# A change to a kernel

A Trainium2 kernel in Tile. Each change is traced through the code before it is run; then its result is given, and at the end why.

## The inputs

From the reference program:

~~~python
kernel_name = 'mk_conv_preact_d2_conv_nchw512_8a238e'
~~~

The reference program's inputs, by name, type and shape:

~~~text
x: float32 [8, 512, 32, 32]
L0_conv_cv1_w: float32 [512, 512, 1, 1]
L0_conv_cv1_bn: float32 [4, 512]
L0_conv_cv2_w: float32 [512, 1024, 1, 1]
L0_conv_cv2_bn: float32 [4, 512]
L0_conv_m_cv1_w: float32 [2, 256, 256, 3, 3]
L0_conv_m_cv1_bn: float32 [2, 4, 256]
L0_conv_m_qkv_w: float32 [2, 768, 256, 1, 1]
L0_conv_m_rw: float32 [2, 1, 4, 64, 1, 32]
L0_conv_m_rh: float32 [2, 1, 4, 64, 32, 1]
L0_conv_m_cv2_w: float32 [2, 256, 256, 1, 1]
L0_conv_m_cv2_bn: float32 [2, 4, 256]
L1_conv_conv: float32 [512, 512, 1, 1]
L1_conv_S: float32 [512, 16]
L1_conv_T: float32 [512, 16]
~~~

## The kernel

This version passes the check below.

~~~python
from contextlib import ExitStack
import concourse.bass as bass
import concourse.tile as tile
from concourse import mybir
from concourse.bass import ts
from concourse.masks import make_identity
from concourse._compat import with_exitstack
F32 = mybir.dt.float32
AF = mybir.ActivationFunctionType
ALU = mybir.AluOpType
AX = mybir.AxisListType
PSUM = bass.MemoryType.PSUM
IN_ORDER = mybir.DependencyInfo(mybir.DependencyClass.NoSync, mybir.DependencyReason.DATA)
P = 128
NB = 8
CT = 4
IT = 2
F = 32
HW = F * F
HALF = 512
NBLK = 2
HD = 64
NG = 16
KT = 8
NGR = 17
BN_CV1, BN_CV2, BN_M1, BN_M2, BN_ALL = 0, 4, 8, 12, 16
@with_exitstack
def conv_preact_kernel(ctx: ExitStack, tc: tile.TileContext, x, cv1, cv2, mcv1, qkv, mcv2, bn, rw, rh, conv, s_in, t_in, out):
    nc = tc.nc
    stt = nc.vector.scalar_tensor_tensor
    def pool(name, bufs, **kw):
        return ctx.enter_context(tc.tile_pool(name=name, bufs=bufs, **kw))
    const = pool("const", 1)
    dram = pool("dram", 1, space=bass.MemoryType.DRAM)
    small = pool("small", 2)
    qp = pool("qp", 2)
    kp_ = pool("kvp", 3)
    stp = pool("stp", 10)
    one = pool("one", 1)
    wp = pool("wp", 4)
    gx = pool("gx", 4)
    wm = pool("wm", 1)
    gy = pool("gy", 4)
    gr = pool("gr", 2)
    tp = pool("tp", 3)
    wt = pool("wt", 3)
    ps_m = pool("ps_m", 1, space=PSUM)
    ps_o = pool("ps_o", 1, space=PSUM)
    ps_f = pool("ps_f", 5, space=PSUM)
    def pair(p, tag, name):
        return p.tile([P, 2, HALF], F32, tag=tag, name=name)
    def bank(name):
        return ps_f.tile([P, HALF], F32, tag="bank", name=name)
    def half_tile(name):
        return tp.tile([P, HALF], F32, tag="t", name=name)
    def flat(t):
        return t.rearrange("p a b -> p (a b)")
    def load(dst, src):
        nc.sync.dma_start(out=dst, in_=src)
    def weights(name, shape, src):
        t = wp.tile([P, *shape], F32, tag="w", name=name)
        load(t, src)
        return t
    bn_sb = const.tile([P, 4, BN_ALL], F32, name="bn_sb")
    s_sb = const.tile([P, 2, CT, NG], F32, name="s_sb")
    rw_sb = const.tile([P, NBLK, IT, F], F32, name="rw_sb")
    rh_sb = const.tile([P, NBLK, IT, F], F32, name="rh_sb")
    w_m1 = [[dram.tile([P, IT, IT, 3, P], F32, name=f"w_m1_{i}_{r}") for r in range(6)] for i in range(NBLK)]
    w_l1 = [dram.tile([P, CT, 256], F32, name=f"w_l1_{c}") for c in range(2)]
    r_dram = [dram.tile([P, IT, HW], F32, name=f"r_{i}") for i in range(NBLK)]
    y_dram = [[dram.tile([P, IT, HW], F32, name=f"y_{n}_{j}") for j in range(4)] for n in range(NB)]
    x2_dram = [dram.tile([P, 2, CT, HALF], F32, name=f"x2_{n}") for n in range(NB)]
    ident = const.tile([P, P], F32, name="ident")
    make_identity(nc, ident)
    ones = const.tile([P, P], F32, name="ones")
    nc.gpsimd.memset(ones, 1.0)
    mhalf = const.tile([P, BN_ALL], F32, name="mhalf")
    nc.gpsimd.memset(mhalf, -0.5)
    gmat = const.tile([P, P], F32, name="gmat")
    nc.gpsimd.memset(gmat, 1.0 / 16.0)
    g3 = gmat.rearrange("p (g e) -> p g e", e=16)
    nc.gpsimd.affine_select(out=g3, in_=g3, pattern=[[-16, 8], [0, 16]], compare_op=ALU.is_ge, fill=0.0, base=0, channel_multiplier=1)
    nc.gpsimd.affine_select(out=g3, in_=g3, pattern=[[16, 8], [0, 16]], compare_op=ALU.is_ge, fill=0.0, base=15, channel_multiplier=-1)
    ybuf = const.tile([P, IT, F + 4, F], F32, name="ybuf")
    nc.vector.memset(ybuf, 0.0)
    planes = [const.tile([P, NGR, F + 2], F32, name=f"plane{j}") for j in range(4)]
    for t in planes:
        nc.gpsimd.memset(t, 0.0)
    plane_count = [0]
    def y_rows(c, h):
        return ybuf[:, c, 1 + 16 * h : 17 + 16 * h].rearrange("p r x -> p (r x)")
    bn_s = const.tile([P, BN_ALL], F32, name="bn_s")
    bn_b = const.tile([P, BN_ALL], F32, name="bn_b")
    def bn_silu(dst, src, col):
        nc.scalar.activation(dst, src, AF.Silu, bias=bn_b[:, col : col + 1], scale=bn_s[:, col : col + 1])
    class GroupNorm:
        def __init__(self, name):
            self.name = name
            self.st = small.tile([P, CT, 2, 6], F32, tag="st", bufs=3, name=f"st_{name}")
        def stats(self, k, h, src):
            nc.vector.bn_stats(self.st[:, k, h], src)
        def mean(self):
            self.mv = small.tile([P, CT, 2], F32, tag="mv", name=f"mv_{self.name}")
            for k in range(CT):
                nc.vector.bn_aggr(self.mv[:, k], self.st[:, k].rearrange("p h s -> p (h s)"))
            ps = bank(f"gm_{self.name}")
            nc.tensor.matmul(ps[:, :CT], gmat, self.mv[:, :, 0], start=True, stop=True)
            self.gm = small.tile([P, CT], F32, tag="gm", name=f"gms_{self.name}")
            nc.vector.tensor_copy(self.gm, ps[:, :CT])
            self.d = small.tile([P, CT], F32, tag="gd", name=f"gd_{self.name}")
            nc.vector.tensor_tensor(self.d, self.mv[:, :, 0], self.gm, ALU.subtract)
            nc.vector.tensor_tensor(self.d, self.d, self.d, ALU.mult)
            nc.vector.tensor_tensor(self.d, self.d, self.mv[:, :, 1], ALU.add)
        def var(self):
            ps = bank(f"gv_{self.name}")
            nc.tensor.matmul(ps[:, :CT], gmat, self.d, start=True, stop=True)
            v = small.tile([P, CT], F32, tag="gv", name=f"gvs_{self.name}")
            nc.vector.tensor_scalar_add(v, ps[:, :CT], 1e-5)
            self.rstd = small.tile([P, CT], F32, tag="gr", bufs=3, name=f"gr_{self.name}")
            nc.gpsimd.tensor_tensor(self.rstd, v, mhalf[:, :CT], ALU.pow)
            self.off = small.tile([P, CT], F32, tag="go", bufs=3, name=f"go_{self.name}")
            stt(self.off, self.gm, -1.0, self.rstd, ALU.mult, ALU.mult)
        def apply(self, k, dst, src):
            nc.scalar.activation(dst, src, AF.Identity, bias=self.off[:, k : k + 1], scale=self.rstd[:, k : k + 1])
    class Whole(float):
        pass
    def accumulate(ps, terms):
        for n, (w, moving) in enumerate(terms):
            nc.tensor.matmul(ps, w, moving, start=(n == 0), stop=(n == len(terms) - 1))
            if n % 2 and n < len(terms) - 1:
                yield 1.72
        return Whole(1.72)
    turn = []
    def in_turn(instruction):
        if turn:
            tc.add_manual_dep(instruction.ins, turn.pop().ins.name, IN_ORDER, reason="order of VectorE")
        turn.append(instruction)
    def act_turn(instruction):
        if act_last:
            tc.add_manual_dep(instruction.ins, act_last.pop().ins.name, IN_ORDER, reason="order of ScalarE")
        act_last.append(instruction)
    act_last = []
    def pe_turn(instruction):
        if pe_last:
            tc.add_manual_dep(instruction.ins, pe_last.pop().ins.name, IN_ORDER, reason="order of TensorE")
        pe_last.append(instruction)
    pe_last = []
    class Spread:
        def __init__(self, ops, delay, gap):
            self.ops, self.done = ops, 0
            for n in range(len(ops)):
                clock.at(delay + gap * n, lambda n=n: self.upto(n + 1))
        def upto(self, n):
            while self.done < n:
                self.done += 1
                in_turn(self.ops[self.done - 1]())
    class Image:
        def __init__(self, n):
            self.n = n
        def load_x(self, h):
            tiles = []
            for kp in range(2):
                t = pair(gx, "gx", f"x_{self.n}_{h}_{kp}")
                load(t, x[self.n, kp, :, :, ts(h, HALF)])
                tiles.append(t)
            return tiles
        def measure_x(self):
            self.gn0 = GroupNorm(f"a{self.n}")
            for h in range(2):
                for kp, t in enumerate(self.load_x(h)):
                    for k in range(2):
                        self.gn0.stats(2 * kp + k, h, t[:, k])
        def norm_x(self, tiles, k=None):
            for k in range(CT) if k is None else (k,):
                t = tiles[k // 2][:, k % 2]
                self.gn0.apply(k, t, t)
        def conv1(self, h, tiles, order=(1, 0)):
            n = self.n
            for cp in order:
                w = weights(f"w_cv1_{n}_{h}_{cp}", (CT, 256), cv1[cp])
                for co in range(IT):
                    ps = bank(f"cv1_{n}_{cp}_{co}_{h}")
                    us = yield from accumulate(ps, [(w[:, k, ts(co, P)], tiles[k // 2][:, k % 2]) for k in range(CT)])
                    t = half_tile(f"y0_{n}_{cp}_{co}_{h}")
                    bn_silu(t, ps, BN_CV1 + IT * cp + co)
                    load(y_dram[n][cp][:, co, ts(h, HALF)], t)
                    yield us
        def load_y(self):
            assert self.halves == 2
            for c in range(IT):
                load(ybuf[:, c, 1 : F + 1].rearrange("p r x -> p (r x)"), y_dram[self.n][1][:, c])
        def transform(self, i, delay, gap):
            name = f"{self.n}_{i}"
            groups = ybuf.rearrange("p c r x -> p (c r x)").rearrange("p (g r x) -> p g r x", r=4, x=F)
            d = self.d = [groups[:, 0:NGR, r] for r in range(4)] + [groups[:, 1 : NGR + 1, r] for r in range(2)]
            tt = nc.vector.tensor_tensor
            t = self.t = {}
            def temp(nm):
                t[nm] = wt.tile([P, NGR, F], F32, tag="wt", name=f"{nm}_{name}")
                return t[nm]
            def plane(r):
                plane_count[0] += 1
                t[r] = planes[plane_count[0] % 4]
                return t[r][:, :, 1 : F + 1]
            self.inputs = Spread(
                [
                    lambda: stt(temp("a"), d[2], -4.0, d[4], ALU.mult, ALU.add),
                    lambda: stt(temp("b"), d[1], -4.0, d[3], ALU.mult, ALU.add),
                    lambda: tt(plane(1), t["a"], t["b"], ALU.add),
                    lambda: tt(plane(2), t["a"], t["b"], ALU.subtract),
                    lambda: tt(temp("a2"), d[4], d[2], ALU.subtract),
                    lambda: tt(temp("b2"), d[3], d[1], ALU.subtract),
                    lambda: stt(plane(3), t["b2"], 2.0, t["a2"], ALU.mult, ALU.add),
                    lambda: stt(plane(4), t["b2"], -2.0, t["a2"], ALU.mult, ALU.add),
                ],
                delay,
                gap,
            )
        def conv3(self, i):
            n = self.n
            name = f"{n}_{i}"
            self.inputs.upto(3)
            t, d = self.t, self.d
            def plane():
                plane_count[0] += 1
                return planes[plane_count[0] % 4]
            def inner(u):
                return u[:, :, 1 : F + 1]
            def product(r, u):
                w = weights(f"w_m1_{name}_{r}", (IT, IT, 3, P), w_m1[i][r])
                ps = bank(f"m1_{name}_{r}")
                terms = [(c, dx) for c in range(IT) for dx in range(3)]
                for co in range(IT):
                    for j, (c, dx) in enumerate(terms):
                        nc.tensor.matmul(
                            ps[:, ts(co, 256)].rearrange("p (t x) -> p t x", x=F),
                            w[:, co, c, dx],
                            u[:, 9 * c : 9 * c + 8, dx : dx + F],
                            start=(j == 0),
                            stop=(j == len(terms) - 1),
                        )
                        if j % 3 == 2 and (co, j) != (1, 5):
                            yield 1.33
                self.ps = ps
            z = self.z = qp.tile([P, IT, HW], F32, tag="z", bufs=1, name=f"z_{name}")
            y4 = z.rearrange("p c (t j x) -> p (c t) j x", j=4, x=F)
            y = [y4[:, :, j] for j in range(4)]
            def tx(ap):
                return ap.rearrange("p (g x) -> p g x", x=F)
            mm, ss, dd = (pair(wm, q, f"{q}_{name}") for q in ("mm", "ss", "dd"))
            yield from product(1, t[1])
            nc.scalar.copy(mm[:, 0], self.ps)
            yield 1.33
            self.inputs.upto(4)
            yield from product(2, t[2])
            self.inputs.upto(8)
            a, b = t["a2"], t["b2"]
            nc.vector.tensor_tensor(ss[:, 0], mm[:, 0], self.ps, ALU.add)
            nc.vector.tensor_tensor(dd[:, 0], mm[:, 0], self.ps, ALU.subtract)
            u0, u5 = plane(), plane()
            nc.gpsimd.tensor_tensor(inner(u0), d[0], d[2], ALU.subtract)
            nc.gpsimd.tensor_tensor(inner(u5), d[5], d[3], ALU.subtract)
            in_turn(stt(inner(u0), inner(u0), 4.0, a, ALU.mult, ALU.add))
            in_turn(stt(inner(u5), b, -4.0, inner(u5), ALU.mult, ALU.add))
            yield 1.33
            yield from product(3, t[3])
            nc.scalar.copy(mm[:, 1], self.ps)
            yield 1.33
            yield from product(4, t[4])
            nc.vector.tensor_tensor(ss[:, 1], mm[:, 1], self.ps, ALU.add)
            nc.vector.tensor_tensor(dd[:, 1], mm[:, 1], self.ps, ALU.subtract)
            sums = Spread(
                [
                    lambda: stt(y[2], tx(ss[:, 1]), 4.0, tx(ss[:, 0]), ALU.mult, ALU.add),
                    lambda: nc.vector.tensor_tensor(ss[:, 0], ss[:, 0], ss[:, 1], ALU.add),
                    lambda: stt(y[1], tx(dd[:, 1]), 2.0, tx(dd[:, 0]), ALU.mult, ALU.add),
                    lambda: stt(dd[:, 0], dd[:, 1], 8.0, dd[:, 0], ALU.mult, ALU.add),
                ],
                1.0,
                1.3,
            )
            yield 1.33
            yield from product(0, u0)
            sums.upto(2)
            nc.vector.tensor_tensor(y[0], tx(self.ps), tx(ss[:, 0]), ALU.add)
            yield 1.33
            yield from product(5, u5)
            sums.upto(4)
            nc.vector.tensor_tensor(y[3], tx(self.ps), tx(dd[:, 0]), ALU.add)
            for co in range(IT):
                bn_silu(z[:, co], z[:, co], BN_M1 + IT * i + co)
            yield 1.33
        def project(self, i):
            name = f"{self.n}_{i}"
            z = self.z
            self.q = qp.tile([P, IT, HW], F32, tag="q", name=f"q_{name}")
            self.k, self.v = [], []
            w = weights(f"w_qkv_{name}", (IT, 768), qkv[i])
            for hp in range(IT):
                k = kp_.tile([P, HW], F32, tag="k", name=f"k_{name}_{hp}")
                v = kp_.tile([P, KT, P], F32, tag="v", name=f"v_{name}_{hp}")
                self.k.append(k)
                self.v.append(v)
                load(k, r_dram[i][:, hp])
                for sel in (1, 0):
                    for h in range(2):
                        ps = bank(f"qk_{name}_{hp}_{sel}_{h}")
                        us = yield from accumulate(
                            ps, [(w[:, c, ts(IT * sel + hp, P)], z[:, c, ts(h, HALF)]) for c in range(IT)]
                        )
                        if sel == 0:
                            nc.scalar.mul(self.q[:, hp, ts(h, HALF)], ps, HD**-0.5)
                        else:
                            dst = k[:, ts(h, HALF)]
                            nc.vector.tensor_tensor(dst, ps, dst, ALU.add)
                        yield us
                for j4 in range(2):
                    ps = bank(f"v_{name}_{hp}_{j4}")
                    for j in range(4):
                        for c in range(IT):
                            nc.tensor.matmul(
                                ps[:, ts(j, P)],
                                z[:, c, ts(4 * j4 + j, P)],
                                w[:, c, 512 + P * hp : 512 + P * hp + P],
                                start=(c == 0),
                                stop=(c == IT - 1),
                            )
                    nc.scalar.copy(v[:, 4 * j4 : 4 * j4 + 4].rearrange("p j c -> p (j c)"), ps)
                    yield 0.89
        def conv_m2(self, i):
            n = self.n
            name = f"{n}_{i}"
            w = weights(f"w_m2_{name}", (IT, 256), mcv2[i])
            q = self.q
            for h in range(2):
                res = pair(gr, "gr", f"res_{name}_{h}")
                load(res, y_dram[n][1 + i][:, :, ts(h, HALF)])
                for co in range(IT):
                    ps = bank(f"m2_{name}_{co}_{h}")
                    us = yield from accumulate(ps, [(w[:, c, ts(co, P)], q[:, c, ts(h, HALF)]) for c in range(IT)])
                    t = half_tile(f"m2s_{name}_{co}_{h}")
                    bn_silu(t, ps, BN_M2 + IT * i + co)
                    dst = y_rows(co, h) if i == 0 else res[:, co]
                    nc.vector.tensor_tensor(dst, res[:, co], t, ALU.add)
                    load(y_dram[n][2 + i][:, co, ts(h, HALF)], dst)
                    yield us
        def load_ys(self, h):
            tiles = []
            for j in range(4):
                t = pair(gy, "gy", f"y_{self.n}_{h}_{j}")
                load(t, y_dram[self.n][j][:, :, ts(h, HALF)])
                tiles.append(t)
            return tiles
        def conv2(self, h, ys):
            n = self.n
            if h == 0:
                self.gn1 = GroupNorm(f"b{n}")
            for cp in range(2):
                res = pair(gr, "gr", f"xr_{n}_{h}_{cp}")
                load(res, x[n, cp, :, :, ts(h, HALF)])
                for c in range(2):
                    co = 2 * cp + c
                    w = weights(f"w_cv2_{n}_{h}_{co}", (2 * CT, P), cv2[co])
                    ps = bank(f"cv2_{n}_{h}_{co}")
                    us = yield from accumulate(ps, [(w[:, k], ys[k // 2][:, k % 2]) for k in range(2 * CT)])
                    t = half_tile(f"cv2s_{n}_{h}_{co}")
                    bn_silu(t, ps, BN_CV2 + co)
                    nc.vector.tensor_tensor(res[:, c], res[:, c], t, ALU.add)
                    self.gn1.stats(co, h, res[:, c])
                    if c == 0:
                        yield us
                load(x2_dram[n][:, h, 2 * cp : 2 * cp + 2], res)
                yield us
        def load_x2(self, h):
            tiles = []
            for kp in range(2):
                t = pair(gy, "gy", f"x2_{self.n}_{h}_{kp}")
                load(t, x2_dram[self.n][:, h, 2 * kp : 2 * kp + 2])
                tiles.append(t)
            return tiles
        def norm_x2(self, tiles, k):
            t = tiles[k // 2][:, k % 2]
            self.gn1.apply(k, t, t)
        def last(self, h, xn):
            n = self.n
            for cp in range(2):
                res = pair(gr, "gr", f"x2r_{n}_{h}_{cp}")
                load(res, x2_dram[n][:, h, 2 * cp : 2 * cp + 2])
                w = weights(f"w_l1_{n}_{h}_{cp}", (CT, 256), w_l1[cp])
                for c in range(2):
                    ps = bank(f"l1_{n}_{h}_{2 * cp + c}")
                    us = yield from accumulate(ps, [(w[:, k, ts(c, P)], xn[k // 2][:, k % 2]) for k in range(CT)])
                    nc.vector.tensor_tensor(res[:, c], ps, res[:, c], ALU.add)
                    if c == 0:
                        yield us
                load(out[n, cp, :, :, ts(h, HALF)], res)
                yield us
    class Unit:
        def __init__(self, im, i, hp, half):
            self.name = f"{im.n}_{i}_{hp}_{half}"
            self.im, self.hp, self.half = im, hp, half
            self.st, self.mx = [], None
        def begin(self):
            self.q, self.k, self.v = self.im.q, self.im.k[self.hp], self.im.v[self.hp]
        def logits(self, t):
            if t == 0:
                self.begin()
            lg = [bank(f"lg_{self.name}_{t}_{h}") for h in range(2)]
            for h in range(2):
                r = slice(HD * h, HD * h + HD)
                pe_turn(
                    nc.tensor.matmul(
                        lg[h], self.k[r, ts(t, P)], self.q[r, self.hp, ts(self.half, HALF)], start=True, stop=True
                    )
                )
            st = pair(stp, "st", f"st_{self.name}_{t}")
            self.st.append(st)
            for h in range(2):
                act_turn(nc.scalar.copy(st[:, h], lg[h]))
            if t == 1:
                self.mx = pair(one, "mx", f"mx_{self.name}")
            for h in range(2 if t else 0):
                so_far = self.st[0] if t == 1 else self.mx
                in_turn(nc.vector.tensor_tensor(self.mx[:, h], so_far[:, h], lg[h], ALU.max))
        def top(self):
            self.nm = small.tile([P, 2, 4], F32, tag="nm", name=f"nm_{self.name}")
            for h in range(2):
                mt = bank(f"mt_{self.name}_{h}").rearrange("p (c i) -> p c i", i=P)
                for c in range(4):
                    pe_turn(nc.tensor.transpose(mt[:, c], self.mx[:, h, ts(c, P)], ident))
                nc.vector.tensor_reduce(self.nm[:, h], mt, AX.X, ALU.max, negate=True)
        def spread(self):
            self.mb = pair(ps_m, "mb", f"mb_{self.name}")
            for h in range(2):
                for c in range(4):
                    pe_turn(
                        nc.tensor.transpose(self.mb[:, h, ts(c, P)], self.nm[:, h, c : c + 1].to_broadcast([P, P]), ident)
                    )
        def soften(self, t):
            st = flat(self.st[t])
            in_turn(nc.vector.tensor_tensor(st, st, flat(self.mb), ALU.add))
        def exponent(self, t):
            st = flat(self.st[t])
            act_turn(nc.scalar.activation(st, st, AF.Exp))
            if t == 1:
                self.acc = pair(one, "acc", f"sum_{self.name}")
            for j in range(4 if t else 0):
                part = slice(256 * j, 256 * j + 256)
                so_far = self.st[0] if t == 1 else self.acc
                nc.gpsimd.tensor_tensor(flat(self.acc)[:, part], flat(so_far)[:, part], st[:, part], ALU.add)
        def values(self, t):
            if t == 0:
                self.po = ps_o.tile([P, HALF], F32, tag="po", name=f"po_{self.name}")
            for h in range(2):
                pe_turn(
                    nc.tensor.matmul(
                        self.po[HD * h : HD * h + HD],
                        self.v[:, t, ts(h, HD)],
                        self.st[t][:, h],
                        start=(t == 0),
                        stop=(t == KT - 1),
                    )
                )
        def finish(self):
            den = bank(f"den_{self.name}")
            for h in range(2):
                pe_turn(
                    nc.tensor.matmul(den[HD * h : HD * h + HD], ones[:, :HD], self.acc[:, h], start=True, stop=True)
                )
            self.rb = half_tile(f"rb_{self.name}")
            nc.scalar.copy(self.rb, den)
        def divide(self, part):
            r = ts(part, HALF // 2)
            nc.vector.reciprocal(self.rb[:, r], self.rb[:, r])
            q = self.q[:, self.hp, ts(self.half, HALF)]
            nc.vector.tensor_tensor(q[:, r], self.po[:, r], self.rb[:, r], ALU.mult)
    def small_parameters():
        nc.scalar.dma_start(out=s_sb[:, 0], in_=s_in)
        nc.scalar.dma_start(out=s_sb[:, 1], in_=t_in)
        nc.scalar.dma_start(out=bn_sb, in_=bn)
        nc.scalar.dma_start(out=rw_sb, in_=rw)
        nc.scalar.dma_start(out=rh_sb, in_=rh)
        nc.vector.tensor_scalar_add(bn_b, bn_sb[:, 3], 1e-3)
        nc.gpsimd.tensor_tensor(bn_s, bn_b, mhalf, ALU.pow)
        nc.vector.tensor_tensor(bn_s, bn_s, bn_sb[:, 0], ALU.mult)
        nc.vector.tensor_tensor(bn_b, bn_sb[:, 2], bn_s, ALU.mult)
        nc.vector.tensor_tensor(bn_b, bn_sb[:, 1], bn_b, ALU.subtract)
    def positions(i):
        for hp in range(IT):
            t = pair(stp, "st", f"r_{i}_{hp}")
            nc.gpsimd.tensor_tensor(
                flat(t).rearrange("p (r c) -> p r c", c=F),
                rw_sb[:, i, hp].unsqueeze(1).to_broadcast([P, F, F]),
                rh_sb[:, i, hp].unsqueeze(2).to_broadcast([P, F, F]),
                ALU.add,
            )
            load(r_dram[i][:, hp], flat(t))
    def transform_weights(i):
        for co in range(IT):
            def piece(nm):
                return flat(pair(stp, "st", f"{nm}_{i}_{co}"))[:, : IT * 3 * P]
            w0, w1, w2 = (piece(f"raw{dy}") for dy in range(3))
            for dy, t in enumerate((w0, w1, w2)):
                load(t, mcv1[i, co, dy])
            a, e, g1, c, f, g3 = (piece(nm) for nm in ("ga", "ge", "g1", "gc", "gf", "g3"))
            nc.scalar.mul(a, w1, 1.0 / 6.0)
            nc.gpsimd.tensor_tensor(e, w0, w2, ALU.add)
            stt(g1, e, -1.0 / 6.0, a, ALU.mult, ALU.subtract)
            stt(e, e, -1.0 / 6.0, a, ALU.mult, ALU.add)
            nc.scalar.mul(a, w0, 0.25)
            nc.scalar.mul(c, w1, 1.0 / 12.0)
            stt(f, w0, 0.25, w2, ALU.mult, ALU.add)
            stt(g3, f, 1.0 / 6.0, c, ALU.mult, ALU.add)
            stt(f, f, 1.0 / 6.0, c, ALU.mult, ALU.subtract)
            for r, t in enumerate((a, g1, e, g3, f, w2)):
                load(w_m1[i][r][:, co].rearrange("p c t o -> p (c t o)"), t)
    table_results = []
    def tables():
        scr = flat(pair(gr, "gr", "scr")).rearrange("p (a k g) -> p a k g", a=8, g=NG)
        gi = scr[:, 0]
        gi_i = scr[:, 7].bitcast(mybir.dt.int32)
        nc.gpsimd.iota(gi_i, pattern=[[0, 2 * CT], [1, NG]], base=-NG, channel_multiplier=0)
        nc.vector.tensor_copy(gi, gi_i)
        full = [P, 2 * CT, NG]
        sc = s_sb.rearrange("p a k g -> p (a k) g")
        cols = small.tile([P, 4, 2 * CT], F32, tag="cols", bufs=1, name="cols")
        top, rsum, gain, idx = (cols[:, j] for j in range(4))
        def wide(v):
            return v.unsqueeze(2).to_broadcast(full)
        e, oh, lower = scr[:, 1], scr[:, 2], scr[:, 3]
        nc.vector.tensor_reduce(top, sc, AX.X, ALU.max)
        nc.vector.tensor_tensor(e, sc, wide(top), ALU.subtract)
        nc.scalar.activation(e, e, AF.Exp)
        nc.vector.tensor_reduce(rsum, e, AX.X, ALU.add)
        nc.vector.reciprocal(rsum, rsum)
        nc.vector.tensor_tensor(e, e, wide(rsum), ALU.mult)
        nc.vector.tensor_reduce(gain, e, AX.X, ALU.max)
        nc.vector.tensor_tensor(oh, e, wide(gain), ALU.is_equal)
        nc.vector.tensor_tensor(oh, oh, gi, ALU.mult)
        nc.vector.tensor_reduce(idx, oh, AX.X, ALU.min)
        nc.vector.tensor_tensor(oh, gi, wide(idx), ALU.is_equal)
        nc.vector.tensor_tensor(lower, gi, wide(idx), ALU.is_gt)
        pre = scr[:, 4]
        nc.vector.tensor_reduce(pre[:, 0], lower[:, CT:].rearrange("p c g -> p g c"), AX.X, ALU.add)
        for k in range(1, CT):
            nc.vector.tensor_tensor(pre[:, k], pre[:, k - 1], oh[:, CT + k - 1], ALU.add)
        yield
        oht = pair(gr, "gr", "oht")[:NG]
        for a in range(2):
            ps = bank(f"oht_{a}")
            for k in range(CT):
                nc.tensor.transpose(ps[:NG, ts(k, P)], oh[:, CT * a + k], ident)
            nc.vector.tensor_copy(oht[:, a], ps[:NG])
        tri = small.tile([P, P], F32, tag="tri", bufs=1, name="tri")
        nc.gpsimd.affine_select(
            out=tri, in_=ones, pattern=[[1, P]], compare_op=ALU.is_gt, fill=0.0, base=0, channel_multiplier=-1
        )
        rank = small.tile([P, CT], F32, tag="rank", bufs=1, name="rank")
        ps = bank("rank").rearrange("p (k g) -> p k g", g=NG)[:, :CT]
        nc.tensor.matmul(ps, ones, pre[:, :CT], start=True, stop=False)
        nc.tensor.matmul(ps, tri, oh[:, CT:], start=False, stop=True)
        nc.vector.tensor_tensor(e[:, :CT], ps, oh[:, CT:], ALU.mult)
        nc.vector.tensor_reduce(rank, e[:, :CT], AX.X, ALU.add)
        table_results.extend((gain, oht, rank))
        yield
    def last_weights(gain, oht, rank):
        weff = [pair(stp, "st", f"weff_{j}") for j in range(2)]
        for j in range(2):
            load(weff[j], conv[:, 2 * j : 2 * j + 2])
        yield
        for k in range(CT):
            ps = bank(f"mask_{k}")
            nc.tensor.matmul(ps, oht[:, 1, ts(k, P)], oht[:, 0], start=True, stop=True)
            wk = weff[k // 2][:, k % 2]
            stt(wk, wk, gain[:, CT + k : CT + k + 1], ps, ALU.mult, ALU.mult)
        yield
        io = pair(stp, "st", "io")
        io_i = io[:, 1].bitcast(mybir.dt.int32)
        nc.gpsimd.iota(io_i, pattern=[[1, HALF]], base=0, channel_multiplier=0)
        nc.vector.tensor_copy(io[:, 0], io_i)
        perm = [pair(stp, "st", f"perm_{j}") for j in range(2)]
        for k in range(CT):
            nc.vector.tensor_scalar(perm[k // 2][:, k % 2], io[:, 0], rank[:, k : k + 1], None, ALU.is_equal)
        yield
        w1 = [pair(stp, "st", f"w1_{j}") for j in range(2)]
        for o in range(CT):
            ps = bank(f"w1_{o}")
            for k in range(CT):
                nc.tensor.matmul(
                    ps, perm[k // 2][:, k % 2, ts(o, P)], weff[k // 2][:, k % 2], start=(k == 0), stop=(k == CT - 1)
                )
            nc.vector.tensor_copy(w1[o // 2][:, o % 2], ps)
            if o % 2:
                yield
        for i in range(CT):
            ps = bank(f"w2_{i}")
            for k in range(CT):
                nc.tensor.matmul(
                    ps, w1[k // 2][:, k % 2, ts(i, P)], perm[k // 2][:, k % 2], start=(k == 0), stop=(k == CT - 1)
                )
            t = half_tile(f"wl_{i}")
            nc.vector.tensor_scalar(t, ps, gain[:, i : i + 1], None, ALU.mult)
            for c in range(2):
                load(w_l1[c][:, i], t[:, ts(c, 256)])
    images = [Image(n) for n in range(NB)]
    slots = []
    for p in range(0, NB, 2):
        slots += [(images[p], 0), (images[p + 1], 0), (images[p], 1), (images[p + 1], 1)]
    units = [Unit(im, i, hp, half) for im, i in slots for hp in range(IT) for half in range(2)]
    class Clock:
        def __init__(self):
            self.now, self.due = 0.0, []
        def at(self, delay, f):
            self.due.append((self.now + delay, f))
        def tick(self, us):
            self.now += us
            while self.due and min(d for d, _ in self.due) <= self.now:
                j = min(range(len(self.due)), key=lambda j: self.due[j][0])
                self.due.pop(j)[1]()
        def run(self, g):
            for us in g:
                self.tick(us)
        def flush(self):
            for _, f in sorted(self.due, key=lambda d: d[0]):
                f()
            self.due.clear()
    clock = Clock()
    class Item:
        def __init__(self):
            self.ready = 0.0
            self.tiles = None
            self.past = set()
        def blocked(self):
            return False
        def early(self):
            pass
        def setup(self):
            pass
    class First(Item):
        def __init__(self, im, h):
            super().__init__()
            self.im, self.h = im, h
        def early(self):
            if self.h == 0:
                self.im.measure_x()
                clock.at(12.0, self.im.gn0.mean)
                clock.at(16.0, self.im.gn0.var)
                self.im.normed = clock.now + 16.0
        def setup(self):
            self.tiles = self.im.load_x(self.h)
            wait = max(5.0, self.im.normed + 0.5 - clock.now)
            for k in range(CT):
                clock.at(wait + 2.0 * k, lambda k=k: self.im.norm_x(self.tiles, k))
            self.ready = clock.now + wait + 8.0
        def body(self):
            yield from self.im.conv1(self.h, self.tiles)
            self.im.halves = self.h + 1
    class Second(Item):
        def __init__(self, im, h):
            super().__init__()
            self.im, self.h = im, h
        def setup(self):
            self.tiles = self.im.load_ys(self.h)
            self.ready = clock.now + 6.0
        def body(self):
            yield from self.im.conv2(self.h, self.tiles)
            if self.h == 1:
                mean, var = (11.0, 16.0) if self.im.n < NB - 1 else (5.0, 8.0)
                clock.at(mean, self.im.gn1.mean)
                clock.at(var, self.im.gn1.var)
                self.im.normed = clock.now + var
                self.im.measured = True
                bg.prepare()
    class Last(Item):
        def __init__(self, im, h):
            super().__init__()
            self.im, self.h = im, h
        def blocked(self):
            return not hasattr(self.im, "measured")
        def setup(self):
            self.tiles = self.im.load_x2(self.h)
            wait = max(5.0, self.im.normed + 0.5 - clock.now)
            for k in range(CT):
                clock.at(wait + 2.0 * k, lambda k=k: self.im.norm_x2(self.tiles, k))
            self.ready = clock.now + wait + 8.0
        def body(self):
            return self.im.last(self.h, self.tiles)
    class Background:
        def __init__(self):
            self.items, self.cur, self.prepared, self.begun = [], None, 0, 0
            self.first = 0
            self.over = 0.0
        def add(self, *items):
            self.items += items
        def prepare(self):
            for j, stage in ((self.first + 1, "early"), (self.first, "early"), (self.first, "setup")):
                if j < len(self.items):
                    it = self.items[j]
                    if stage not in it.past and not (stage == "setup" and it.blocked()):
                        it.past.add(stage)
                        getattr(it, stage)()
        def take(self, us, force=False, wait=False):
            us, self.over = us - self.over, 0.0
            done, cost = 0.0, Whole()
            while done < us or not isinstance(cost, Whole):
                if self.cur is None:
                    self.prepare()
                    if self.first == len(self.items):
                        return
                    it = self.items[self.first]
                    if "setup" not in it.past or (clock.now < it.ready and not force):
                        if not wait:
                            return
                        done += 0.5
                        yield Whole(0.5)
                        continue
                    if clock.now < it.ready:
                        clock.flush()
                    self.first += 1
                    self.cur = (it, it.body())
                    self.prepare()
                it, g = self.cur
                cost = next(g, None)
                if cost is None:
                    self.cur, cost = None, Whole()
                    continue
                done += cost
                yield cost
            self.over = done - us
    bg = Background()
    def call(f, *a):
        f(*a)
        return
        yield
    def finishing(im):
        bg.add(Second(im, 0), Second(im, 1), held.pop(), Last(im, 0))
        held.append(Last(im, 1))
        bg.prepare()
    def slot_filler(s):
        prev = slots[s - 1] if s else (None, 0)
        nxt = slots[s + 1] if s + 1 < len(slots) else (None, 0)
        todo, needed = [], 0.0
        def add(us, g):
            nonlocal needed
            todo.append((us, g))
            needed += us
        im, i = nxt
        add(8.0, bg.take(8.0))
        if im and i == 1:
            add(7.0, im.conv_m2(0))
            add(0.0, call(im.transform, 1, 2.0, 3.3))
            add(9.0, bg.take(9.0))
        products = im.conv3(i) if im else iter(())
        if prev[1] == 1:
            if im:
                add(21.3, (us for _, us in zip(range(16), products)))
            add(7.0, prev[0].conv_m2(1))
            add(0.0, call(lambda: finishing(prev[0])))
        if im:
            add(10.7 if prev[1] == 1 else 32.0, products)
            add(7.0, bg.take(7.0))
        if im:
            add(21.0, im.project(i))
        if s + 2 < len(slots) and slots[s + 2][1] == 0:
            add(0.0, call(slots[s + 2][0].load_y))
            add(0.0, call(slots[s + 2][0].transform, 0, 8.0, 3.3))
        rest = SHARE - needed if im else 70.0
        if rest > 0:
            todo.append((rest, bg.take(rest, wait=True)))
        total = sum(c for c, _ in todo)
        return needed, total, todo
    SHARE = 103.0
    small_parameters()
    def start(im, pool_, tag):
        n = im.n
        im.gn0 = GroupNorm(f"a{n}")
        tiles = {}
        for h in range(2):
            for kp in range(2):
                t = tiles[h, kp] = pair(pool_, tag, f"x_{n}_{h}_{kp}")
                load(t, x[n, kp, :, :, ts(h, HALF)])
                for k in range(2):
                    im.gn0.stats(2 * kp + k, h, t[:, k])
        return tiles
    def start_norm(im, tiles):
        for h in range(2):
            im.norm_x([tiles[h, kp] for kp in range(2)])
    def start_conv(im, tiles, w):
        n = im.n
        for cp in (1, 0):
            for h in range(2):
                for co in range(IT):
                    ps = bank(f"cv1_{n}_{cp}_{co}_{h}")
                    terms = [(w[cp][:, k, ts(co, P)], tiles[h, k // 2][:, k % 2]) for k in range(CT)]
                    us = yield from accumulate(ps, terms)
                    t = half_tile(f"y0_{n}_{cp}_{co}_{h}")
                    bn_silu(t, ps, BN_CV1 + IT * cp + co)
                    load(y_dram[n][cp][:, co, ts(h, HALF)], t)
                    yield us
        im.halves = 2
    first, second = images[:2]
    tiles = start(first, gx, "gx")
    w = [weights(f"w_cv1_{cp}", (CT, 256), cv1[cp]) for cp in (1, 0)][::-1]
    first.gn0.mean()
    first.gn0.var()
    start_norm(first, tiles)
    tiles2 = start(second, gy, "gy")
    clock.at(5.0, second.gn0.mean)
    clock.at(9.0, second.gn0.var)
    clock.at(11.0, lambda: start_norm(second, tiles2))
    clock.at(12.0, lambda: transform_weights(0))
    ranks = tables()
    clock.at(14.0, lambda: next(ranks))
    clock.at(26.0, lambda: next(ranks))
    clock.run(start_conv(first, tiles, w))
    first.load_y()
    bg.add(*(First(m, h) for m in images[2:] for h in range(2)))
    held = [bg.items.pop()]
    clock.run(start_conv(second, tiles2, w))
    positions(0)
    bg.prepare()
    first.transform(0, 0.0, 0.0)
    side = last_weights(*table_results)
    for n, us in enumerate(first.conv3(0)):
        clock.tick(us)
        if n % 3 == 0:
            next(side, None)
    for _ in side:
        pass
    transform_weights(1)
    positions(1)
    clock.run(bg.take(7.0, force=True))
    clock.run(first.project(0))
    second.load_y()
    second.transform(0, 8.0, 1.3)
    for t in range(0, KT, 2):
        units[0].logits(t)
        units[0].logits(t + 1)
        clock.run(bg.take(6.8))
    before = None
    for s in range(len(slots)):
        needed, total, todo = slot_filler(s)
        state = {"done": 0.0}
        def filler():
            for us, g in todo:
                start = state["done"]
                for cost in g:
                    clock.tick(cost)
                    state["done"] += cost
                    yield
                state["done"] = max(state["done"], start + us)
        fill = filler()
        def advance(share):
            goal = max(share * total, min(1.0, share / 0.74) * needed + 0.1)
            while state["done"] < goal:
                if next(fill, "end") == "end":
                    break
        steps = 4 * (KT + 2)
        for j in range(4):
            u = units[4 * s + j]
            nxt = units[4 * s + j + 1] if 4 * s + j + 1 < len(units) else None
            base = j * (KT + 2)
            advance((base + 0.7) / steps)
            u.top()
            clock.tick(0.9)
            advance((base + 1.4) / steps)
            u.spread()
            clock.tick(0.9)
            advance((base + 2) / steps)
            for t in range(0, KT, 2):
                if before and t == 0:
                    before.finish()
                    clock.tick(0.9)
                u.soften(t)
                u.soften(t + 1)
                if t:
                    u.exponent(t)
                lag = u if t else before
                if lag:
                    lag.values((t - 2) % KT)
                    lag.values((t - 1) % KT)
                    clock.tick(2.0)
                if before and t == 0:
                    before.divide(0)
                    before.divide(1)
                if nxt:
                    nxt.logits(t)
                    nxt.logits(t + 1)
                    clock.tick(2.0)
                if not t:
                    u.exponent(t)
                u.exponent(t + 1)
                advance((base + 4 + t) / steps)
            before = u
        for _ in fill:
            pass
    before.finish()
    before.values(KT - 2)
    before.values(KT - 1)
    before.divide(0)
    before.divide(1)
    im = images[NB - 1]
    clock.run(bg.take(7.0, force=True))
    clock.run(im.conv_m2(1))
    finishing(im)
    bg.add(*held)
    clock.run(bg.take(1e3, force=True))
def kernel(**inputs):
    import numpy as np
    import concourse.bacc as bacc
    from concourse.bass_utils import run_bass_kernel_spmd
    a = {k: np.asarray(v) for k, v in inputs.items()}
    def tiled(w):
        w = w.reshape(*w.shape[:-2], -1, P, w.shape[-1])
        return np.swapaxes(w, -3, -2)
    def bn_cols(p):
        return p.reshape(4, -1, P).transpose(2, 0, 1)
    def halves(w):
        return w.reshape(P, -1, 2, 256).transpose(2, 0, 1, 3)
    m1, m2 = a["L0_conv_m_cv1_bn"], a["L0_conv_m_cv2_bn"]
    bns = [a["L0_conv_cv1_bn"], a["L0_conv_cv2_bn"], *m1, *m2]
    taps = a["L0_conv_m_cv1_w"].reshape(NBLK, IT, P, IT, P, 3, 3).transpose(0, 1, 5, 4, 3, 6, 2)
    arrays = {
        "x": a["x"].reshape(NB, 2, 2, P, HW).transpose(0, 1, 3, 2, 4),
        "cv1": halves(tiled(a["L0_conv_cv1_w"][:, :, 0, 0].T)),
        "cv2": a["L0_conv_cv2_w"][:, :, 0, 0].reshape(CT, P, 2 * CT, P).transpose(0, 3, 2, 1),
        "mcv1": taps.reshape(NBLK, IT, 3, P, IT * 3 * P),
        "qkv": tiled(a["L0_conv_m_qkv_w"][:, :, :, 0, 0].transpose(0, 2, 1)),
        "mcv2": tiled(a["L0_conv_m_cv2_w"][:, :, :, 0, 0].transpose(0, 2, 1)),
        "bn": np.concatenate([bn_cols(p) for p in bns], axis=2),
        "rw": a["L0_conv_m_rw"].reshape(NBLK, IT, P, F).transpose(2, 0, 1, 3),
        "rh": a["L0_conv_m_rh"].reshape(NBLK, IT, P, F).transpose(2, 0, 1, 3),
        "conv": tiled(a["L1_conv_conv"][:, :, 0, 0]),
        "s": tiled(a["L1_conv_S"]),
        "t": tiled(a["L1_conv_T"]),
    }
    nc = bacc.Bacc("TRN2", target_bir_lowering=False, num_devices=1)
    given, args = {}, []
    for name, v in arrays.items():
        v = np.ascontiguousarray(v)
        given[f"in_{name}"] = v
        args.append(nc.dram_tensor(f"in_{name}", v.shape, mybir.dt.from_np(v.dtype), kind="ExternalInput").ap())
    args.append(nc.dram_tensor("out_0", (NB, 2, P, 2, HW), F32, kind="ExternalOutput").ap())
    with tile.TileContext(nc) as tc:
        conv_preact_kernel(tc, *args)
    r = run_bass_kernel_spmd(nc, [given], core_ids=[0])
    return r.results[0]["out_0"].transpose(0, 1, 3, 2, 4).reshape(NB, 512, F, F)
~~~

## The check

Each version is built for the chip and then run in the instruction-level simulator with its race detector on. The run must end, and the outputs must be finite and agree with the reference within bounds. A version can fail by a data race, a semaphore race, a deadlock, NaN or inf, wrong values, a read of memory that it has not written, or a refusal by the build. The simulator fills memory that was never written with NaN and refuses most reads of bytes that still belong to an earlier tile. Tile gives a tile its slot at its first write; tiles of one tag take their slots in the order in which the code first writes them, while other ready work may be reordered; a deadlock over slots is found when the kernel is built.

## Change 1, to the kernel above

~~~diff
--- before.py
+++ after.py
@@ -121,7 +121,9 @@
             self.off = small.tile([P, CT], F32, tag="go", bufs=3, name=f"go_{self.name}")
             stt(self.off, self.gm, -1.0, self.rstd, ALU.mult, ALU.mult)
         def apply(self, k, dst, src):
-            nc.scalar.activation(dst, src, AF.Identity, bias=self.off[:, k : k + 1], scale=self.rstd[:, k : k + 1])
+            return nc.scalar.activation(
+                dst, src, AF.Identity, bias=self.off[:, k : k + 1], scale=self.rstd[:, k : k + 1]
+            )
     class Whole(float):
         pass
     def accumulate(ps, terms):
@@ -154,6 +156,18 @@
             while self.done < n:
                 self.done += 1
                 in_turn(self.ops[self.done - 1]())
+    class Later:
+        def __init__(self, delay):
+            self.delay, self.waiting = delay, []
+        def add(self, f):
+            self.waiting.append(f)
+            clock.at(self.delay, lambda: self.upto(f))
+        def upto(self, f):
+            while f in self.waiting:
+                self.waiting.pop(0)()
+        def flush(self):
+            if self.waiting:
+                self.upto(self.waiting[-1])
     class Image:
         def __init__(self, n):
             self.n = n
@@ -171,9 +185,11 @@
                     for k in range(2):
                         self.gn0.stats(2 * kp + k, h, t[:, k])
         def norm_x(self, tiles, k=None):
-            for k in range(CT) if k is None else (k,):
-                t = tiles[k // 2][:, k % 2]
-                self.gn0.apply(k, t, t)
+            for j in range(CT) if k is None else (k,):
+                t = tiles[j // 2][:, j % 2]
+                a = self.gn0.apply(j, t, t)
+                if k is not None:
+                    act_turn(a)
         def conv1(self, h, tiles, order=(1, 0)):
             n = self.n
             for cp in order:
@@ -332,6 +348,7 @@
             name = f"{n}_{i}"
             w = weights(f"w_m2_{name}", (IT, 256), mcv2[i])
             q = self.q
+            later = Later(2.0)
             for h in range(2):
                 res = pair(gr, "gr", f"res_{name}_{h}")
                 load(res, y_dram[n][1 + i][:, :, ts(h, HALF)])
@@ -341,8 +358,12 @@
                     t = half_tile(f"m2s_{name}_{co}_{h}")
                     bn_silu(t, ps, BN_M2 + IT * i + co)
                     dst = y_rows(co, h) if i == 0 else res[:, co]
-                    nc.vector.tensor_tensor(dst, res[:, co], t, ALU.add)
-                    load(y_dram[n][2 + i][:, co, ts(h, HALF)], dst)
+                    def add(h=h, co=co, dst=dst, src=res[:, co], t=t):
+                        in_turn(nc.vector.tensor_tensor(dst, src, t, ALU.add))
+                        load(y_dram[n][2 + i][:, co, ts(h, HALF)], dst)
+                    later.add(add)
+                    if (h, co) == (1, IT - 1):
+                        later.flush()
                     yield us
         def load_ys(self, h):
             tiles = []
@@ -355,6 +376,7 @@
             n = self.n
             if h == 0:
                 self.gn1 = GroupNorm(f"b{n}")
+            later = Later(3.0)
             for cp in range(2):
                 res = pair(gr, "gr", f"xr_{n}_{h}_{cp}")
                 load(res, x[n, cp, :, :, ts(h, HALF)])
@@ -365,12 +387,15 @@
                     us = yield from accumulate(ps, [(w[:, k], ys[k // 2][:, k % 2]) for k in range(2 * CT)])
                     t = half_tile(f"cv2s_{n}_{h}_{co}")
                     bn_silu(t, ps, BN_CV2 + co)
-                    nc.vector.tensor_tensor(res[:, c], res[:, c], t, ALU.add)
-                    self.gn1.stats(co, h, res[:, c])
-                    if c == 0:
-                        yield us
-                load(x2_dram[n][:, h, 2 * cp : 2 * cp + 2], res)
-                yield us
+                    def add(cp=cp, c=c, co=co, res=res, t=t):
+                        in_turn(nc.vector.tensor_tensor(res[:, c], res[:, c], t, ALU.add))
+                        self.gn1.stats(co, h, res[:, c])
+                        if c == 1:
+                            load(x2_dram[n][:, h, 2 * cp : 2 * cp + 2], res)
+                    later.add(add)
+                    if (cp, c) == (1, 1):
+                        later.flush()
+                    yield us
         def load_x2(self, h):
             tiles = []
             for kp in range(2):
@@ -380,7 +405,7 @@
             return tiles
         def norm_x2(self, tiles, k):
             t = tiles[k // 2][:, k % 2]
-            self.gn1.apply(k, t, t)
+            act_turn(self.gn1.apply(k, t, t))
         def last(self, h, xn):
             n = self.n
             for cp in range(2):
~~~

### Trace

1. The diff, hunk by hunk.
- `GroupNorm.apply` now returns its ScalarE instruction.
- New class `Later`: a FIFO of closures fired by `clock.at`, by `upto` or by `flush`.
- `Image.norm_x`: with `k` given, the activation joins the `act_turn` chain; tiles of pool `gx`, tag "gx", 4 slots.
- `conv_m2`: the VectorE add and its store are deferred by 2.0 and the add joins `in_turn`; tags "t" (3 slots), "gr" (2), `ybuf`, `y_dram`.
- `conv2`: add, `bn_stats` and store deferred by 3.0; tags "t", "gr", `gn1.st`, `x2_dram`.
- `norm_x2`: the activation joins `act_turn`; pool `gy`, tag "gy", 4 slots.

2. Names and operands. `apply` returns what `nc.scalar.activation` returns, and `act_turn` uses `.ins` as it does on `nc.scalar.copy`. The closures bind `h`, `co`, `dst`, `t`, `res` as defaults, so a late call uses the right tiles. `Later.upto(f)` does nothing once `f` has been popped, so a clock event after `flush` is harmless. Shapes and engines of the adds are unchanged.

3. Does a reader come before a deferred store is traced? In `conv_m2`, `if (h, co) == (1, IT - 1): later.flush()` runs before the last yield, and `transform` of block 1 and `finishing` come after the generator in `todo`. In `conv2` the flush at `(1, 1)` precedes the end of `Second.body`, which alone schedules `gn1.mean` and sets `measured`. `load_x2` is gated by `blocked()`. Program order of writes and reads holds.

4. Slots of tag "t". `conv_m2` has two terms per group, so each group costs 1.72. Tile 0 is written at 0, tile 1 at 1.72, and the tick to 3.44 fires add 0 before tile 2. At most two are pending, plus `rb`, which is divided before any further filler step. Three slots suffice. In `conv2` a group costs 4 × 1.72 = 6.88, more than the delay 3.0, so each add falls inside the next group's yields, before that group's tile.

5. Slots of tag "gr". In `conv_m2` the load of `res` for h=1 comes while the add of (0,1) is pending. If a paused `conv2` holds the other slot, that load waits for h=0's release. That release needs add (0,1), whose `in_turn` predecessors are earlier instructions, none needing the h=1 tile. No cycle is seen there.

6. `norm_x` in the chain. `First.setup` loads two "gx" tiles while the current item holds two; the `measure_x` tiles are read only by `bn_stats`, so they drain. The norm comes at least 0.5 after `var` in program order. Nothing the norm needs sits behind a later `act_turn`.

7. `norm_x2` in the chain: what does its tile wait for? `Background.take` does `self.first += 1`, `self.cur = (it, it.body())`, `self.prepare()`, so the next item is set up as the current one starts. `finishing` queues `Second(im, 0), Second(im, 1), held.pop(), Last(im, 0)` and then holds `Last(im, 1)`. At the first call the popped item is a `First`. At the second call, for image 1, it is `Last(images[0], 1)`, directly behind `Second(images[1], 1)`.

8. So when `Second(1,1)` starts, `Last(0,1).setup` runs: image 0 is measured, `load_x2` writes two "gy" tiles, and `wait = max(5.0, ...)` is 5.0 since `normed` is long past. Norms are traced at +5, +7, +9 and +11. The "gy" pool has 4 slots, and `Second(1,1)` holds all four through its `load_ys`. Each `co` reads `ys[k // 2]` for k = 0..7, so every one of the four tiles is read last by `co = 3`. No "gy" slot is released before the matmuls of `co = 3`.

9. Is `co = 3` traced after the norm? Its first matmul is traced after 3 × 6.88 = 20.64 of `conv2`'s own time; the norm at k=0 is traced at clock +5, while `conv2` is in its first group. Clock time also includes the attention's ticks, so the norm can only fall earlier in `conv2`'s own time. The norm needs a tile that a later `co = 3` frees. Before the change this was only a late, unchained activation that other ScalarE work could overtake.

10. What stands between the norm and `co = 3`? During the slots the filler is cut by `advance((base + 4 + t) / steps)`. One step of two t values advances about 2/40 of a total near 103, some 5 units, then runs `nxt.logits(t)` and `nxt.logits(t + 1)`: four `bank` tiles. From the norm to 20.64 of `conv2` there are therefore about two or more such rounds, eight or so `lg` banks. Each is read by `act_turn(nc.scalar.copy(st[:, h], lg[h]))`, now ordered after the norm.

11. Closing the circle. `ps_f` has 5 slots of tag "bank", first written in code order, so the bank `cv2_1_1_3` is written after those `lg` banks. The `lg` banks are released only after their chained copies. The copies follow the norm. The norm waits for the `x2` load, the load for a "gy" slot, that slot for the `co = 3` matmuls, and these for a bank behind the `lg` banks. With at least five `lg` banks in between, this cannot be satisfied. Reordering other ready work gives no way out, since each link is a dependence, a slot or a first-write order.

12. Could it happen only where no attention follows? The final `bg.take(1e3, force=True)` has no attention copies chained behind it, but `finishing` is called during slots for each of the images before the last. The pair `Second(im,1)` then held `Last` recurs for each image from 1 on. Image 1's `finishing` is called in slot 4 of 16, and the `First` items queued ahead must be done in time for the `load_y` assertions, so several of these pairs fall among attention units.

13. Do the deferred adds add a failure met earlier? Steps 4 and 5 found none, and races are held off by Tile's own tracking of tile accesses.

14. Weighing: the one fault found is the circle of step 11, from `act_turn(self.gn1.apply(k, t, t))` against four "gy" slots held until `co = 3`. It should come up when the kernel is built, ahead of any numeric result. The remaining doubt is the exact count of `lg` banks between, which was estimated rather than listed. The forecast is a deadlock over slots.

Verdict before the run: it deadlocks (chance of passing: 14 in 100).

### Result

The version deadlocked.

~~~text
DeadlockException: Deadlock detected!
Tile k_3_1_1_8084 (needed by I-8086, InstDMACopy from kernel.py::59) is waiting for a slot of tag 'k' of pool 'kvp' (bufs=3); all of that tag's slots are held by k_2_1_0_6967, k_2_1_1_7077, k_3_1_0_8010.
Tile x2_0_1_0_7296 (needed by I-7297, InstDMACopy from kernel.py::59) is waiting for a slot of tag 'gy' of pool 'gy' (bufs=4); all of that tag's slots are held by y_1_1_0_6373, y_1_1_1_6375, y_1_1_2_6377, y_1_1_3_6379.
Tile res_3_0_0_7451 (needed by I-7452, InstDMACopy from kernel.py::59) is waiting for a slot of tag 'gr' of pool 'gr' (bufs=2); all of that tag's slots are held by xr_1_1_0_7300, xr_1_1_1_7368.
Tile w_m1_3_1_2_7673 (needed by I-7674, InstDMACopy from kernel.py::59) is waiting for a slot of tag 'w' of pool 'wp' (bufs=4); all of that tag's slots are held by w_cv2_1_1_3_7518, w_l1_0_1_0_7579, w_m1_3_1_1_7628, w_m2_3_0_7449.
If the tiles on a line above must be live at the same time, raise bufs= for their tag or give some of them another tag.
  line 969, in kernel: with tile.TileContext(nc) as tc:
~~~

## Trying a fix

Steps 8 to 11 found this fault. The message's x2_0_1_0_7296 is the `Last` tile that waits for tag 'gy' (bufs=4), held by y_1_1_0_6373 to y_1_1_3_6379. The `act_turn` in `norm_x2` closes the circle, so that line alone is undone.

~~~diff
--- before.py
+++ after.py
@@ -406,5 +406,5 @@
         def norm_x2(self, tiles, k):
             t = tiles[k // 2][:, k % 2]
-            act_turn(self.gn1.apply(k, t, t))
+            self.gn1.apply(k, t, t)
         def last(self, h, xn):
             n = self.n
~~~

Later ScalarE copies no longer wait for the norm of an `x2` tile, so the `lg` banks drain, `co = 3` runs and the "gy" slots come free. The chained `norm_x` needs only "gx" slots whose last readers are traced earlier, and each deferred add needs only earlier work. At most two pending "t" tiles stand beside `rb`. The remaining risk is a second circle through "gr" or "t" that the first one hid. Chance of passing: 85 in 100.

The patched version passed the check.

The pass confirms that the chain entry in `norm_x2` was the fault, and that no second circle through "gr" or "t" was hidden; the patched version was not run on a chip. The patch cures the fault and gives up only the fixed ScalarE place of the `Last` norms. The chained `norm_x` and the deferred adds stay. Setting up a `Last` only after the matmuls that free its "gy" slots are traced is another possible place to mend; it was not run.

## Why change 1 failed

The rule that decides the case is the settled one: tiles of one tag are first written in the order in which the code writes them. A manual order edge adds a dependence that no reordering can get round, so a link that waits for a slot must not stand ahead of links on which the work that frees the slot depends. Before the change the norm was outside the ScalarE chain, and later copies could overtake it.

On a chip. The build stops while the instructions are being ordered, so no program exists and nothing reaches a chip.

The trace in hindsight. Step 8 decided it, with steps 7 and 9 to 11: "gy" held until `co = 3`, the norm chained ahead of the copies. The message bears out the wait for "gy" and its four holders; the pass of the patched version bears out the chain link. The recounts hold: 6.88 a group, 20.64 to `co = 3`, four `lg` banks a round.

Step 11's "at least five" rested on the estimate in step 10 and is more than needed, since stuck `pe_turn` links plus first-write order can block the bank without five full slots; the message lists no full bank tag. Step 12's doubt is settled: it happens among attention units, and the numbers place `w_m2_3_0_7449` before `w_cv2_1_1_3_7518`, so other work was traced between the norm and `co = 3`. Step 13 holds too: the deferred adds stayed in the patched version, and it passed.

To carry over. When an instruction that waits for a pool slot is made a link of a manual order chain, check whether the slot's release depends, through that chain itself, another order chain or the slots of any tag, on a later link of the chain.
